# A change to a kernel

A Trainium2 kernel in raw Bass. Each change is traced through the code before it is run; then its result is given, and at the end why.

## The inputs

The reference program's inputs, by name, type and shape:

~~~text
x: float32 [64, 128, 256]
ctx_1024: float32 [64, 128, 256]
mask_Bx1x1xS2_if1: int32 [64, 1, 1, 128]
L0_xattn_W_Q: float32 [16, 256, 16]
L0_xattn_W_K: float32 [16, 256, 16]
L0_xattn_W_V: float32 [16, 256, 16]
L0_xattn_g_w: float32 [256, 256]
L0_xattn_g_b: float32 [256]
L0_xattn_out_w: float32 [256, 256]
L0_xattn_out_b: float32 [256]
L0_ffn_W_r: float32 [256, 256]
L0_ffn_W_k: float32 [256, 256]
L0_ffn_W_v: float32 [256, 256]
L0_ffn_mu_r: float32 [256]
L0_ffn_mu_k: float32 [256]
L1_xattn_Wq: float32 [256, 256]
L1_xattn_bq: float32 [256]
L1_xattn_Wk: float32 [256, 256]
L1_xattn_bk: float32 [256]
L1_xattn_Wv: float32 [256, 256]
L1_xattn_bv: float32 [256]
L1_xattn_Wo: float32 [256, 256]
L1_xattn_bo: float32 [256]
L1_ffn_w_gate: int32 [768, 256]
L1_ffn_w_up: int32 [768, 256]
L1_ffn_w_down: int32 [256, 768]
~~~

## The kernel

This version passes the check below. Parts that the changes do not touch are left out, as marked.

~~~python
from contextlib import ExitStack
import concourse.bass as bass
from concourse import mybir
P = 128
SEQ = 64
GS = 2
NG = SEQ // GS
D = 256
NC = D // P
H = 16
HD = D // H
HP = 2 * HD
PAIRS = H // 2
QUADS = H // 4
HID = 768
NHC = HID // P
EPS = 1e-5
NEWTON = 3
NEG = -1e9
F32 = mybir.dt.float32
F32R = mybir.dt.float32r
BF16 = mybir.dt.bfloat16
I32 = mybir.dt.int32
ALU = mybir.AluOpType
# ... lines 25 to 31 stand in the diff
if len(AB_ITEMS) % 2 or len(CD_ITEMS) % 2:
    raise ValueError("each ring bank has the same number of items in every iteration")
def later(it):
    return not (isinstance(it, int) and it == 0)
class Signal:
    def __init__(self, sem, per):
        self.sem, self.per = sem, per
    def after(self, it, count=None):
        return self.sem, it * self.per + (self.per if count is None else count)
class Ring:
    def __init__(self, banks, filled, drained, items):
        self.banks, self.filled_sems, self.drained_sems = banks, filled, drained
        n_banks = len(banks)
        self.where = {n: (i % n_banks, i // n_banks) for i, n in enumerate(items)}
        self.per = len(items) // n_banks
    def bank(self, name):
        return self.banks[self.where[name][0]]
    def reused(self, it, name):
        return later(it) or self.where[name][1] > 0
    def free(self, it, name):
        b, k = self.where[name]
        return self.drained_sems[b], it * self.per + k
    def full(self, it, name):
        b, k = self.where[name]
        return self.filled_sems[b], it * self.per + k + 1
    def read(self, it, name):
        b, k = self.where[name]
        return self.drained_sems[b], it * self.per + k + 1
    def filled(self, name):
        return self.filled_sems[self.where[name][0]]
    def drained(self, name):
        return self.drained_sems[self.where[name][0]]
def build(nc, io):
    ctx = ExitStack()
    with ctx:
        def sb(name, shape, dt=F32):
            return ctx.enter_context(nc.sbuf_tensor(name, shape, dt))
# ... lines 69 to 72 left out
        names = ["a_q", "a_q_rot", "a_k", "a_k_rot", "a_v", "a_gate", "a_out",
                 "b_r", "b_k", "b_v", "c_q", "c_k", "c_v", "c_out"]
# ... lines 75 to 77 left out
        W["d_down"] = (sb("d_down_hi", [P, NHC, D], F32R), sb("d_down_lo", [P, NHC, D], F32R))
# ... lines 79 to 93 left out
        COL = {"mu_r": 0, "mu_k": 2, "bq": 4, "bk": 6, "even": 8, "odd": 9}
# ... lines 95 to 105 left out
        class Chain:
            def __init__(self, n):
# ... lines 108 to 110 left out
                self.t2 = sb(f"{n}_t2", [P, 2 * D])
                self.qk = sb(f"{n}_qk", [P, 2, 2 * D])
                self.qv_hi = sb(f"{n}_qv_hi", [P, NC, GS, 2, P], F32R)
                self.qv_lo = sb(f"{n}_qv_lo", [P, NC, GS, 2, P], F32R)
                self.k_hi = sb(f"{n}_k_hi", [P, NC, GS * P], F32R)
                self.k_lo = sb(f"{n}_k_lo", [P, NC, GS * P], F32R)
                self.o_sb = [self.qk[:, 0, :], self.qk[:, 1, :] if n == "ab" else self.t2[:]]
# ... lines 118 to 124 left out
        AB, CD = Chain("ab"), Chain("cd")
        A0 = Norm("a0")
        products = [AB.t1[:], AB.t2[:]] + [AB.p[:, i].rearrange("p s a t -> p (s a t)") for i in range(2)]
# ... lines 128 to 143 left out
        r_cd = Ring(CD.ring, [sem("cd_filled0"), sem("cd_filled1")], [sem("cd_drained0"), sem("cd_drained1")], CD_ITEMS)
# ... lines 145 to 148 left out
        S = signals(
# ... lines 150 to 153 left out
            b_stats=2, b_aggr=2, b_small=2, b_rstd=1, b_xhat=2, b_d=1, b_xr=2, b_xk=2,
            b_xr_hi=1, b_xr_lo=1, b_xk_hi=1, b_xk_lo=1, b_relu=1, b_k2_hi=1, b_k2_lo=1, b_x2=1,
            mask_in=16, c_mask=1, c_kcols=1, c_stats=2, c_aggr=2, c_small=2, c_rstd=1, c_xhat=2, c_x_hi=1,
            c_k_hi=1, c_k_lo=1, c_kv=2, c_q_hi=NC, c_q_lo=1, c_qv_hi=2, c_qv_lo=2, c_xb=1,
            c_part0=NC, c_part1=NC, c_pv=PAIRS, c_osb=2, c_rz=2, c_y_hi=1,
            d_stats=2, d_aggr=2, d_small=2, d_rstd=1, d_xhat=2, d_x_hi=1,
            d_th=NHC, d_a=NHC, d_h_hi=NHC, d_h_lo=NHC, d_down=NHC, d_x4=1, out_done=16,
# ... lines 161 to 171 left out
        def flat(x):
            n = len(x.shape)
            names_ = "abcdef"[:n - 1]
            return x[:].rearrange("p " + " ".join(names_) + " -> p (" + " ".join(names_) + ")")
        def raw(x):
            return x.bitcast(F32)
# ... lines 178 to 180 left out
        stage = [AB.qk[:, 0], AB.qk[:, 1], CD.qk[:, 0], CD.qk[:, 1]]
        wf = [flat(AB.v)[:, 0:512], flat(AB.v)[:, 512:1024], flat(CD.p)[:, 0:512], flat(CD.p)[:, 512:1024]]
        SLOTS = len(stage)
# ... lines 184 to 187 left out
        places = [flat(CD.p)[:, 0:512], flat(CD.p)[:, 512:1024], CD.qk[:, 0], flat(CD.xb), CD.t1[:], CD.t2[:]]
        NPLACES = len(places)
        d_parts = []
        for n in ("d_gate", "d_up", "d_down"):
            src = io[n].rearrange("(c p) n -> p c n", p=P)
            for k in range(3):
                cut = (slice(None), slice(2 * k, 2 * k + 2)) if n == "d_down" else \
# ... lines 195 to 204 left out
        def _(sp):
# ... lines 206 to 210 left out
            def loads(u):
# ... lines 212 to 216 left out
                if later(u):
                    sp.wait_ge(*r_ab.full(u - 1, "ctx_T"))
# ... lines 219 to 231 left out
            for dst, src in ((rope[:], io["rope"]), (ident[:], io["ident"]),
# ... lines 233 to 235 left out
                             (CD.t2[:, 0:P], io["sel"][:, PAIRS * P:(PAIRS + 1) * P])):
                sp.dma_start(dst, src).then_inc(load, 16)
# ... lines 238 to 258 left out
        def _(pe):
# ... lines 260 to 294 left out
            def scores(ch, bank, p):
                for s in range(GS):
                    pe.matmul(bank[:, s * 256:(s + 1) * 256], rows_of(ch.k_hi, p, s), queries_of(ch.qv_hi, p, s),
                              start=(s == 0), stop=False, skip_group_check=True)
            def scores_lo(ch, bank, p, last):
                for s in range(GS):
                    pe.matmul(bank[:, s * 256:(s + 1) * 256], rows_of(ch.k_lo, p, s), queries_of(ch.qv_hi, p, s),
                              start=False, stop=False, skip_group_check=True)
                    ins = pe.matmul(bank[:, s * 256:(s + 1) * 256], rows_of(ch.k_hi, p, s), queries_of(ch.qv_lo, p, s),
# ... lines 304 to 340 left out
            def a_gate(u):
                bank = r_ab.bank("gate")
                if r_ab.reused(u, "gate"):
                    pe.wait_ge(*r_ab.free(u, "gate"))
                token_major(bank, "a_gate", AB.x_hi)
                ins = token_major_lo(bank, "a_gate", AB.x_lo)
                ins.then_inc(r_ab.filled("gate"), 1)
# ... lines 348 to 408 left out
            def a_y_T(u):
                bank = r_ab.bank("y_T")
                if r_ab.reused(u, "y_T"):
                    pe.wait_ge(*r_ab.free(u, "y_T"))
                pe.wait_ge(*S["a_yg"].after(u))
                transposes(bank, AB.t2[:]).then_inc(r_ab.filled("y_T"), 1)
            def a_out(u):
# ... lines 416 to 420 left out
                pe.wait_ge(*r_ab.read(u, "y_T"))
                ins = token_major_lo(bank, "a_out", AB.y[:, 1])
                ins.then_inc(r_ab.filled("out"), 1)
            def x1_T(u):
                bank = r_ab.bank("x1_T")
                if r_ab.reused(u, "x1_T"):
                    pe.wait_ge(*r_ab.free(u, "x1_T"))
                pe.wait_ge(*S["b_xhat"].after(u))
                transposes(bank, AB.t1[:]).then_inc(r_ab.filled("x1_T"), 1)
            def b_recept(u):
                bank = r_ab.bank("recept")
                if r_ab.reused(u, "recept"):
                    pe.wait_ge(*r_ab.free(u, "recept"))
                pe.wait_ge(*S["b_xr_hi"].after(u))
                token_major(bank, "b_r", AB.x_hi)
                pe.wait_ge(*S["b_xr_lo"].after(u))
                ins = token_major_lo(bank, "b_r", AB.x_lo)
                ins.then_inc(r_ab.filled("recept"), 1)
            def b_key(u):
                bank = r_ab.bank("key")
                if r_ab.reused(u, "key"):
                    pe.wait_ge(*r_ab.free(u, "key"))
                pe.wait_ge(*S["b_xk_hi"].after(u))
                channel_major(bank, (("b_k", 0), ("b_k", P)), AB.k_hi)
                pe.wait_ge(*S["b_xk_lo"].after(u))
                ins = channel_major_lo(bank, (("b_k", 0), ("b_k", P)), AB.k_lo)
                ins.then_inc(r_ab.filled("key"), 1)
            def b_mix(u):
                bank = r_ab.bank("mix")
                if r_ab.reused(u, "mix"):
                    pe.wait_ge(*r_ab.free(u, "mix"))
# ... lines 452 to 455 left out
                ins.then_inc(r_ab.filled("mix"), 1)
            def c_k(u):
                bank = r_ab.bank("c_k")
                if r_ab.reused(u, "c_k"):
                    pe.wait_ge(*r_ab.free(u, "c_k"))
                channel_major(bank, (("c_k", 0), ("c_k", P)), c_hi)
                ins = channel_major_lo(bank, (("c_k", 0), ("c_k", P)), c_lo)
                ins.then_inc(r_ab.filled("c_k"), 1)
            def c_v(u):
                bank = r_ab.bank("c_v")
                if r_ab.reused(u, "c_v"):
                    pe.wait_ge(*r_ab.free(u, "c_v"))
                token_major(bank, "c_v", c_hi)
                ins = token_major_lo(bank, "c_v", c_lo)
                ins.then_inc(r_ab.filled("c_v"), 1)
            def c_x_T(j):
# ... lines 472 to 477 left out
                transposes(bank, CD.qk[:, 0, :]).then_inc(r_early.filled("x_T"), 1)
# ... lines 479 to 487 left out
            def c_rough(j, p):
                bank = r_early.bank(f"rough{p}")
                if r_early.reused(j, f"rough{p}"):
                    pe.wait_ge(*r_early.free(j, f"rough{p}"))
                if p == 0:
                    pe.wait_ge(*S["c_q_hi"].after(j))
                    pe.wait_ge(*S["c_kv"].after(j))
                    pe.wait_ge(*S["c_mask"].after(j))
                c, g = p // 4, p % 4
                r = slice(32 * g, 32 * g + 32)
                ins = None
                for s in range(GS):
                    dst = bank[:, s * 256:(s + 1) * 256]
                    kv = CD.y[r, :, :, :].rearrange("p v c (s k) -> p v c s k", s=GS)[:, :, c, s, :]
                    pe.matmul(dst, q_hi[r, c, s * P:(s + 1) * P], kv, start=True, stop=False)
                    ins = pe.matmul(dst, sel[:, PAIRS, :], mask_add[:, s * P:(s + 1) * P].rearrange("r (o k) -> r o k", o=1)
                                    .broadcast_to([P, 2, P]), start=False, stop=True)
                ins.then_inc(r_early.filled(f"rough{p}"), 1)
# ... lines 506 to 535 left out
            def c_attend(j, p):
                pe.wait_ge(*r_cd.read(j, f"score{p}"))
                if p == 0:
                    pe.wait_ge(*r_ab.read(j, "c_v"))
# ... lines 540 to 544 left out
                attend(CD, p).then_inc(S["c_pv"].sem, 1)
# ... lines 546 to 551 left out
            def c_y_T(j):
                bank = r_cd.bank("y_T")
                if r_cd.reused(j, "y_T"):
                    pe.wait_ge(*r_cd.free(j, "y_T"))
                pe.wait_ge(*r_cd.read(j, "o_T0"))
                pe.wait_ge(*r_cd.read(j, "o_T1"))
                transposes(bank, CD.t1[:]).then_inc(r_cd.filled("y_T"), 1)
            def c_out(j):
# ... lines 560 to 564 left out
                pe.wait_ge(*r_cd.read(j, "y_T"))
# ... lines 566 to 573 left out
            def d_hidden(j, i):
                bank = r_cd.bank(f"hidden{i}")
                if r_cd.reused(j, f"hidden{i}"):
                    pe.wait_ge(*r_cd.free(j, f"hidden{i}"))
                if i == 0:
                    pe.wait_ge(*S["d_x_hi"].after(j))
                channel_major(bank, (("d_gate", i * P), ("d_up", i * P)), CD.x_hi)
                if i == 0:
                    pe.wait_ge(*r_cd.read(j, "x3_T"))
                ins = channel_major_lo(bank, (("d_gate", i * P), ("d_up", i * P)), CD.x_lo)
                ins.then_inc(r_cd.filled(f"hidden{i}"), 1)
            def d_down(j, i):
                acc = CD.o[:, 0:2, :, :].rearrange("p a b c -> p (a b c)")
                w_hi, w_lo = W["d_down"][0][:, i, :], W["d_down"][1][:, i, :]
                h_hi = CD.qv_hi[:, i % 2, 0, :, :].rearrange("p a b -> p (a b)")
                h_lo = CD.qv_lo[:, i % 2, 0, :, :].rearrange("p a b -> p (a b)")
                pe.wait_ge(*S["d_h_hi"].after(j, i + 1))
                for s in range(GS):
                    for w in (w_hi, w_lo):
                        pe.matmul(acc[:, s * D:(s + 1) * D], h_hi[:, s * P:(s + 1) * P], w,
                                  start=(i == 0 and s == 0 and w is w_hi), stop=False, skip_group_check=True)
                pe.wait_ge(*S["d_h_lo"].after(j, i + 1))
                for s in range(GS):
                    ins = pe.matmul(acc[:, s * D:(s + 1) * D], h_lo[:, s * P:(s + 1) * P], w_hi,
                                    start=False, stop=(i == NHC - 1), skip_group_check=True)
                ins.then_inc(S["d_down"].sem, 1)
            def body(u, j, i, n=None):
                ab, c, d = u is not None, j is not None, i is not None
                if ab:
                    a_q(u)
                    a_q_rot(u)
                    a_k(u)
                    a_k_rot(u)
                if d:
                    x3_T(i)
                if ab:
                    a_v(u)
                if d:
                    d_hidden(i, 0)
                    d_hidden(i, 1)
                for p in range(PAIRS):
                    if ab:
                        a_score(u, p)
# ... lines 617 to 624 stand in the diff
                        d_down(i, 1)
                    if d and p == 2:
                        d_hidden(i, 3)
                    if d and p == 3:
                        d_down(i, 2)
                    if c and p == 3:
                        c_q(j)
                    if d and p == 4:
                        d_hidden(i, 4)
                    if d and p == 5:
                        d_down(i, 3)
                    if c and p >= 4:
                        c_rough(j, p - 4)
                if ab:
                    a_attend(u, PAIRS - 1)
                if d:
                    d_hidden(i, 5)
                if c:
                    c_rough(j, 4)
                if ab:
                    a_o_T(u, 0)
                    a_o_T(u, 1)
                if d:
# ... lines 648 to 659 stand in the diff
                    c_k(u)
                if c:
                    c_max_T(j)
                for p in range(PAIRS + 1):
                    if c and p < PAIRS:
                        c_score(j, p)
                    if ab and p == 1:
# ... lines 667 to 684 stand in the diff
                    c_y_T(j)
                if n is not None:
                    x_T(n)
                    ctx_T(n)
                if c:
                    c_out(j)
            pe.wait_ge(load, 16 * NLOAD)
            pe.wait_ge(mask_prep, 4)
            pe.transpose(AB.ring[0][:, 0:SEQ], CD.t2[0:SEQ, 0:P], ident[0:SEQ, 0:SEQ])
            pe.transpose(AB.ring[0][:, SEQ:2 * SEQ], CD.t2[0:SEQ, P:2 * P], ident[0:SEQ, 0:SEQ]).then_inc(mask_T, 1)
            pe.wait_ge(w_lo_done[0], NW // 2)
            pe.wait_ge(w_lo_done[1], NW // 2)
            pe.wait_ge(dve_const, NDVE_CONST)
            pe.wait_ge(act_const, NACT_CONST)
            x_T(0)
            ctx_T(0)
            body(0, None, None, 1)
            pe.wait_ge(dw_lo_done, ND)
            body(1, 0, None, 2)
            with pe.Fori(2, NG - 1) as u:
                body(u, u - 1, u - 2, u + 1)
            body(NG - 1, NG - 2, NG - 3)
            body(None, NG - 1, NG - 2)
            body(None, None, NG - 1)
        @block.scalar
        def _(act):
            def ctx_hi(u):
                bank = r_ab.bank("ctx_T")
                act.wait_ge(*r_ab.full(u, "ctx_T"))
                act.activation(flat(c_hi), bank[:], ACT.Copy).then_inc(S["a_c_hi"].sem, 1)
            def x_hi(ring, it, item, dst, sig):
                bank = ring.bank(item)
                act.wait_ge(*ring.full(it, item))
                act.activation(flat(dst), bank[:], ACT.Copy).then_inc(S[sig].sem, 1)
            def values(u):
                bank = r_ab.bank("v")
                act.wait_ge(*r_ab.full(u, "v"))
                act.activation(AB.v[:, :, :, 0:HD].rearrange("p s h e -> p (s h) e"),
                                          bank[:].rearrange("p (a e) -> p a e", e=HD), ACT.Copy).then_inc(r_ab.drained("v"), 1)
            def by_parity(dst, src, par):
                return act.activation(dst[:].rearrange("p c s a t -> p (c s) a t")[:, :, par, :],
                                      src.rearrange("p (a t) -> p a t", t=P), ACT.Copy,
                                      scale=cols[:, COL["even"] + par:COL["even"] + par + 1])
            def a_qv_high(u):
                act.wait_ge(*S["a_qk"].after(u, 1))
                for par in range(2):
                    by_parity(AB.qv_hi, AB.qk[:, 0, :], par).then_inc(S["a_qv_hi"].sem, 1)
            def qv_high(j):
                act.wait_ge(*S["c_q_hi"].after(j))
                if later(j):
                    act.wait_ge(*S["d_down"].after(j - 1))
                for par in range(2):
                    by_parity(CD.qv_hi, raw(flat(q_hi)), par).then_inc(S["c_qv_hi"].sem, 1)
            def qv_low(j):
                act.wait_ge(*S["c_q_lo"].after(j))
                for par in range(2):
                    by_parity(CD.qv_lo, CD.qk[:, 0, :], par).then_inc(S["c_qv_lo"].sem, 1)
            def a_th(u):
                act.wait_ge(*r_ab.read(u, "gate"))
                act.wait_ge(*S["a_ssq"].after(u))
                act.activation(flat(AB.p[:, 1]), AB.t2[:], ACT.Tanh, scale=0.5).then_inc(S["a_th"].sem, 1)
            def a_k_hi(u):
                act.wait_ge(*S["a_qk"].after(u, 2))
                act.activation(flat(AB.k_hi), AB.qk[:, 1, :], ACT.Copy).then_inc(S["a_k_hi"].sem, 1)
# ... lines 749 to 752 left out
            def a_o(u, s):
                bank = r_ab.bank(f"o_T{s}")
                act.wait_ge(*r_ab.full(u, f"o_T{s}"))
# ... lines 756 to 761 left out
            def y_hi(ring, it, ch, n):
                bank = ring.bank("y_T")
                act.wait_ge(*ring.full(it, "y_T"))
                act.activation(flat(ch.y[:, 0]), bank[:], ACT.Copy).then_inc(S[n + "_y_hi"].sem, 1)
            def b_xs(u):
                bank = r_ab.bank("x1_T")
                act.wait_ge(*r_ab.full(u, "x1_T"))
                act.activation(xs[:, :, :, 1:P + 1].rearrange("p c s t -> p (c s) t"),
                                          bank[:].rearrange("p (a t) -> p a t", t=P), ACT.Copy).then_inc(r_ab.drained("x1_T"), 1)
            def b_xr_hi(u):
                act.wait_ge(*S["b_xr"].after(u))
                act.activation(flat(AB.x_hi), AB.t2[:], ACT.Copy).then_inc(S["b_xr_hi"].sem, 1)
            def b_xk_hi(u):
                act.wait_ge(*S["b_xk"].after(u))
                act.activation(flat(AB.k_hi), AB.qk[:, 0, :], ACT.Copy).then_inc(S["b_xk_hi"].sem, 1)
            def b_th(u):
                bank = r_ab.bank("recept")
                act.wait_ge(*r_ab.full(u, "recept"))
                act.wait_ge(*S["b_xr_lo"].after(u))
                act.activation(AB.t2[:], bank[:], ACT.Tanh, scale=0.5).then_inc(r_ab.drained("recept"), 1)
            def b_relu(u):
                bank = r_ab.bank("key")
                act.wait_ge(*r_ab.full(u, "key"))
                act.activation(AB.qk[:, 1, :], bank[:], ACT.Relu).then_inc(S["b_relu"].sem, 1)
            def b_k2_hi(u):
                act.wait_ge(*r_ab.read(u, "key"))
                act.activation(flat(AB.y[:, 0]), AB.t1[:], ACT.Copy).then_inc(S["b_k2_hi"].sem, 1)
            def plus_bias(ring, j, item, slot, col):
                bank = ring.bank(item)
                act.wait_ge(*ring.full(j, item))
                for m in range(NC):
                    ins = act.activation(CD.qk[:, slot, m * 256:(m + 1) * 256], bank[:, m * 256:(m + 1) * 256],
                                         ACT.Identity, bias=col[:, m:m + 1])
                ins.then_inc(ring.drained(item), 1)
            def c_k_hi(j):
                act.wait_ge(*r_ab.read(j, "c_k"))
                act.activation(flat(CD.k_hi), CD.qk[:, 1, :], ACT.Copy).then_inc(S["c_k_hi"].sem, 1)
            def c_q_hi(j):
                bank = r_early.bank("q")
                act.wait_ge(*r_early.full(j, "q"))
# ... lines 802 to 804 left out
            def c_mT(j):
                bank = r_cd.bank("max_T")
                act.wait_ge(*r_cd.full(j, "max_T"))
                act.activation(flat(m_T), bank[:].bitcast(BF16)[:, 0:GS * 2 * P], ACT.Copy).then_inc(r_cd.drained("max_T"), 1)
            def c_exp(j, p):
                bank = r_cd.bank(f"score{p}")
                act.wait_ge(*r_cd.full(j, f"score{p}"))
# ... lines 812 to 815 left out
                if p >= 2:
                    act.wait_ge(*S["c_pv"].after(j, p - 1))
# ... lines 818 to 821 left out
            def d_th(j, i):
                bank = r_cd.bank(f"hidden{i}")
                act.wait_ge(*r_cd.full(j, f"hidden{i}"))
                act.activation(CD.t1[:, (i % 2) * 256:(i % 2) * 256 + 256], bank[:, 0:256], ACT.Tanh,
                               scale=0.5 / 127.0).then_inc(S["d_th"].sem, 1)
            def d_h_hi(j, i):
                act.wait_ge(*r_cd.read(j, f"hidden{i}"))
                if i >= 2:
                    act.wait_ge(*S["d_down"].after(j, i - 1))
                act.activation(flat(CD.qv_hi[:, i % 2, 0]), CD.t2[:, (i % 2) * 256:(i % 2) * 256 + 256],
# ... lines 832 to 839 left out
            def body(u, j, i, n=None):
# ... lines 841 to 866 left out
                    c_q_hi(j)
                if ab:
                    osb(AB, "a", u, 0)
                if not later(u if ab else 1):
                    for k in range(4, ND):
                        d_weight_hi(k)
                if c:
                    plus_bias(r_early, j, "q", 0, bq4)
                if d:
                    d_th(i, 4)
                    d_h_hi(i, 4)
                if ab:
                    osb(AB, "a", u, 1)
                if d:
                    d_th(i, 5)
                    d_h_hi(i, 5)
                if ab:
                    a_o(u, 0)
                    a_o(u, 1)
                    a_sq(u, 0)
                    a_sq(u, 1)
                if c:
                    qv_high(j)
                    qv_low(j)
                if ab:
                    a_th(u)
                    plus_bias(r_ab, u, "c_k", 1, cols[:, COL["bk"]:COL["bk"] + 2])
                if c:
                    c_mT(j)
                for p in range(PAIRS):
                    if c:
                        c_exp(j, p)
                    if ab and p == 1:
                        y_hi(r_ab, u, AB, "a")
                    if ab and p == 5:
                        b_xs(u)
# ... lines 903 to 916 stand in the diff
                if n is not None:
                    first_his(n)
            for i, n in enumerate(names):
                act.wait_ge(w_ready, i + 1)
                act.activation(flat(W[n][0]), wf[i % SLOTS], ACT.Copy).then_inc(w_hi_done, 1)
            act.wait_ge(load, 16 * NLOAD)
            act.wait_ge(mask_T, 1)
            for i in range(2):
                act.activation(key_tab[:, :, i], AB.ring[0][:, i * SEQ:(i + 1) * SEQ], ACT.Copy).then_inc(act_const, 1)
            act.activation(bq4[:], cols[:, COL["bq"]:COL["bq"] + 2], ACT.Copy, scale=0.25).then_inc(act_const, 1)
            act.wait_ge(act_const, NACT_CONST)
            first_his(0)
            act.wait_ge(v_zero, 1)
            body(0, None, None, 1)
            act.wait_ge(dw_lo_done, ND)
            body(1, 0, None, 2)
            with act.Fori(2, NG - 1) as u:
                body(u, u - 1, u - 2, u + 1)
            body(NG - 1, NG - 2, NG - 3)
            body(None, NG - 1, NG - 2)
            body(None, None, NG - 1)
        @block.vector
        def _(dve):
            def stats(nm, it, n, x):
                for s in range(GS):
                    dve.bn_stats(nm.stats[:, s, :], x[:, s, :]).then_inc(S[n + "_stats"].sem, 1)
                for s in range(GS):
                    dve.wait_ge(*S[n + "_stats"].after(it, s + 1))
                    apart(dve)
                    dve.bn_aggr(nm.mv[:, s, :], nm.stats[:, s, :]).then_inc(S[n + "_aggr"].sem, 1)
            def low(ring, it, item, sig, lo, hi):
                bank = ring.bank(item)
                dve.wait_ge(*ring.full(it, item))
                dve.wait_ge(*S[sig].after(it))
                dve.tensor_tensor(lo, bank[:], raw(hi), ALU.subtract).then_inc(ring.drained(item), 1)
            def table(i):
                return rope[:, i:i + 1, :].broadcast_to([P, 2 * GS, P])
            def rows(x):
                return x.rearrange("p (a t) -> p a t", t=P)
            def a_gate(u):
                bank = r_ab.bank("gate")
                dve.wait_ge(*r_ab.full(u, "gate"))
                dve.tensor_tensor(AB.t2[:].rearrange("p (s n) -> p s n", s=GS), bank[:].rearrange("p (s n) -> p s n", s=GS),
                                             bias[:, 0:1, :].broadcast_to([P, GS, D]), ALU.add).then_inc(r_ab.drained("gate"), 1)
            def a_sg(u):
                dve.wait_ge(*S["a_th"].after(u))
                dve.scalar_tensor_tensor(flat(sg), flat(AB.p[:, 1]), 1.0, AB.t2[:], ALU.add, ALU.mult).then_inc(S["a_sg"].sem, 1)
            def a_rotate(u, i):
                item = ("q", "q_rot", "k", "k_rot")[i]
                bank = r_ab.bank(item)
                dve.wait_ge(*r_ab.full(u, item))
                dve.tensor_tensor(rows(products[i]), rows(bank[:]), table(i), ALU.mult).then_inc(r_ab.drained(item), 1)
            def a_qv_low(u):
                for par in range(2):
                    dve.wait_ge(*S["a_qv_hi"].after(u, par + 1))
                    dve.scalar_tensor_tensor(AB.qv_lo[:].rearrange("p c s a t -> p (c s) a t")[:, :, par, :],
                                             rows(AB.qk[:, 0, :]), cols[:, COL["even"] + par:COL["even"] + par + 1],
                                             raw(AB.qv_hi[:]).rearrange("p c s a t -> p (c s) a t")[:, :, par, :],
                                             ALU.mult, ALU.subtract).then_inc(S["a_qv_lo"].sem, 1)
            def c_values(u):
                bank = r_ab.bank("c_v")
                dve.wait_ge(*r_ab.full(u, "c_v"))
                if later(u):
                    dve.wait_ge(*r_cd.full(u - 1, "o_T1"))
                dve.tensor_tensor(CD.v[:, :, :, 0:HD], bank[:].rearrange("p (s h e) -> p s h e", s=GS, e=HD),
                                             bias[:, 2:3, :].rearrange("p o (h e) -> p o h e", e=HD).broadcast_to([P, GS, H, HD]),
                                             ALU.add).then_inc(r_ab.drained("c_v"), 1)
            def k_low(ch, it, n):
                dve.wait_ge(*S[n + "_k_hi"].after(it))
                dve.tensor_tensor(flat(ch.k_lo), ch.qk[:, 1, :], raw(flat(ch.k_hi)), ALU.subtract).then_inc(S[n + "_k_lo"].sem, 1)
            def a_decay(u, p):
                bank = r_ab.bank(f"score{p}")
                dve.wait_ge(*r_ab.full(u, f"score{p}"))
                if p >= 2:
                    dve.wait_ge(*S["a_pv"].after(u, p - 1))
                dve.tensor_tensor(AB.p[:, p % 2].rearrange("k s a q -> k s (a q)"),
                                             bank[:].rearrange("k (s n) -> k s n", s=GS),
                                             decay[:, 2 * p:2 * p + 2, :].rearrange("k (o a) q -> k o (a q)", o=1).broadcast_to([P, GS, 2 * P]),
                                             ALU.mult).then_inc(r_ab.drained(f"score{p}"), 1)
            def heads(bank):
                return bank[:].rearrange("p (h e) -> p h e", e=HP)[:, :, 0:HD]
            def a_ssq(u, s):
                dve.wait_ge(*S["a_sq"].after(u, s + 1))
                dve.tensor_reduce(ssq[:, s, :], flat(AB.p[:, 1])[:, s * D:(s + 1) * D].rearrange("p (h e) -> p h e", e=HD),
                                  AX_X, ALU.add).then_inc(S["a_ssq"].sem, 1)
            def a_y(u, s):
                dve.wait_ge(*r_ab.read(u, f"o_T{s}"))
                dve.wait_ge(*S["a_grstd"].after(u))
                dve.tensor_tensor(flat(AB.p[:, 0])[:, s * D:(s + 1) * D].rearrange("p (h e) -> p h e", e=HD),
                                  AB.t1[:, s * D:(s + 1) * D].rearrange("p (h e) -> p h e", e=HD),
                                  gn_rstd[:, s, :].rearrange("p (h o) -> p h o", o=1).broadcast_to([P, H, HD]),
                                  ALU.mult).then_inc(S["a_y"].sem, 1)
            def a_yg(u, s):
                dve.wait_ge(*S["a_y"].after(u, s + 1))
                dve.wait_ge(*S["a_sg"].after(u))
                dve.tensor_tensor(AB.t2[:, s * D:(s + 1) * D], flat(AB.p[:, 0])[:, s * D:(s + 1) * D], sg[:, s, :],
                                  ALU.mult).then_inc(S["a_yg"].sem, 1)
            def residual(ring, it, ch, n):
                bank = ring.bank("out")
                dve.wait_ge(*ring.full(it, "out"))
                dve.wait_ge(*S[n + "_xb"].after(it))
                dve.tensor_tensor(flat(ch.xb), bank[:], flat(ch.xb), ALU.add).then_inc(ring.drained("out"), 1)
            def b_shift(u):
                dve.wait_ge(*r_ab.read(u, "x1_T"))
                now = xs[:, :, :, 1:P + 1].rearrange("p c s t -> p (c s) t")
# ... lines 1022 to 1037 stand in the diff
                dve.wait_ge(*S["b_relu"].after(u))
                dve.tensor_tensor(AB.t1[:], bank[:], AB.qk[:, 1, :], ALU.mult).then_inc(r_ab.drained("key"), 1)
            def b_k2_lo(u):
                dve.wait_ge(*S["b_k2_hi"].after(u))
                dve.tensor_tensor(flat(AB.y[:, 1]), AB.t1[:], raw(flat(AB.y[:, 0])), ALU.subtract).then_inc(S["b_k2_lo"].sem, 1)
            def b_mixed(u):
                bank = r_ab.bank("mix")
                dve.wait_ge(*r_ab.full(u, "mix"))
                dve.wait_ge(*r_ab.read(u, "recept"))
                dve.scalar_tensor_tensor(flat(AB.p[:, 0]), AB.t2[:], 1.0, bank[:], ALU.add, ALU.mult).then_inc(r_ab.drained("mix"), 1)
            def b_x2(u):
                dve.wait_ge(*r_ab.read(u, "mix"))
                if later(u):
                    dve.wait_ge(*S["c_xb"].after(u - 1))
                    dve.wait_ge(*S["c_xhat"].after(u - 1))
                dve.tensor_tensor(flat(x2), flat(AB.xb), flat(AB.p[:, 0]), ALU.add).then_inc(S["b_x2"].sem, 1)
            def c_masks(j):
                dve.wait_ge(*S["mask_in"].after(j))
                dve.tensor_scalar(mask_add[:], mask_row[:], 0.0, NEG, ALU.is_equal, ALU.mult).then_inc(S["c_mask"].sem, 1)
                dve.tensor_copy(kcols[:], key_tab[:, seqs(j), :]).then_inc(S["c_kcols"].sem, 1)
            def c_kv(j):
                dve.wait_ge(*r_ab.read(j, "c_k"))
                for par in range(2):
                    dve.tensor_scalar(flat(CD.y[:, par]), CD.qk[:, 1, :], cols[:, COL["even"] + par:COL["even"] + par + 1],
                                      None, ALU.mult).then_inc(S["c_kv"].sem, 1)
            def c_max(j, p):
                bank = r_early.bank(f"rough{p}")
                dve.wait_ge(*r_early.full(j, f"rough{p}"))
                dve.tensor_reduce(mx[:, p, :, :].rearrange("q s a -> q (s a)"),
                                             bank[:].rearrange("q (a k) -> q a k", k=P), AX_X, ALU.max).then_inc(r_early.drained(f"rough{p}"), 1)
            def c_parts(j):
                dve.wait_ge(*r_early.read(j, f"rough{PAIRS - 1}"))
                parts_ = mx_parts[:].rearrange("q s a g r -> q (s a) g r")
                for c in range(NC):
                    m = mx[:, 4 * c:4 * c + 4, :, :].rearrange("q g s a -> q (s a) g")
                    dve.tensor_copy(parts_[:, :, :, c], m).then_inc(S["c_part0"].sem, 1)
                for c in range(NC):
                    m = mx[:, 4 * c:4 * c + 4, :, :].rearrange("q g s a -> q (s a) g")
                    dve.wait_ge(*S["c_part0"].after(j, c + 1))
                    dve.tensor_tensor(parts_[:, :, :, NC + c], m, parts_[:, :, :, c], ALU.subtract).then_inc(S["c_part1"].sem, 1)
            def c_y(j, s):
                bank = r_cd.bank(f"o_T{s}")
                dve.wait_ge(*r_cd.full(j, f"o_T{s}"))
# ... lines 1081 to 1085 left out
            def d_h(j, i):
                bank = r_cd.bank(f"hidden{i}")
                dve.wait_ge(*r_cd.full(j, f"hidden{i}"))
# ... lines 1089 to 1094 left out
                dve.tensor_tensor(CD.t2[:, half_], bank[:, 256:512], CD.t1[:, half_], ALU.mult).then_inc(r_cd.drained(f"hidden{i}"), 1)
            def d_x4(j):
                dve.wait_ge(*S["d_down"].after(j))
# ... lines 1098 to 1107 left out
            def body(u, j, i, n=None):
# ... lines 1109 to 1151 left out
                        d_h(i, 4)
                    if c and p >= 4:
                        c_max(j, p - 4)
                if not later(u if ab else 1):
                    dve.wait_ge(dw_staged[1], 16 * (ND - NPLACES))
                    for k in range(NPLACES, ND):
                        d_weight(k)
                if d:
                    d_h(i, 5)
                if c:
                    c_max(j, 4)
                    c_max(j, 5)
                if ab:
                    a_ssq(u, 0)
                    a_ssq(u, 1)
                if c:
                    c_max(j, 6)
                if d:
                    d_x4(i)
                if ab:
                    a_gate(u)
                if c:
                    c_max(j, 7)
                    c_parts(j)
                if ab:
                    a_sg(u)
                    a_y(u, 0)
                    a_y(u, 1)
                    a_yg(u, 0)
                    a_yg(u, 1)
                if ab:
                    low(r_ab, u, "y_T", "a_y_hi", flat(AB.y[:, 1]), flat(AB.y[:, 0]))
                    residual(r_ab, u, AB, "a")
                    dve.wait_ge(*r_ab.read(u, "out"))
                    stats(AB.norm, u, "b", AB.xb)
                if n is not None:
# ... lines 1188 to 1194 stand in the diff
                    c_y(j, 0)
# ... lines 1196 to 1202 stand in the diff
                    low(r_cd, j, "y_T", "c_y_hi", flat(CD.y[:, 1]), flat(CD.y[:, 0]))
                if n is not None:
                    low(r_ab, n, "x_T", "a_x_hi", flat(AB.x_lo), flat(AB.x_hi))
                if ab:
                    b_x2(u)
                if n is not None:
                    low(r_ab, n, "ctx_T", "a_c_hi", flat(c_lo), flat(c_hi))
            dve.memset(half[:], -0.5).then_inc(dve_const, 1)
            dve.memset(one_half[:], 1.5).then_inc(dve_const, 1)
            dve.memset(CD.v[:], 0.0).then_inc(dve_const, 1)
            dve.wait_ge(dve_const, 3)
            dve.memset(CD.v[:, :, :, HD:HD + 1], 1.0).then_inc(dve_const, 1)
            dve.memset(xs[:, :, :, 0:1], 0.0).then_inc(dve_const, 1)
            dve.memset(mask_row[:], 1).then_inc(dve_const, 1)
            dve.memset(mx_parts[:], 0.0).then_inc(dve_const, 1)
            def weight(i):
                dve.wait_ge(w_staged[i % SLOTS], 16 * (i // SLOTS + 1))
                if i >= SLOTS:
                    dve.wait_ge(w_lo_done[i % 2], (i - SLOTS) // 2 + 1)
                n, src, dst = names[i], stage[i % SLOTS], wf[i % SLOTS]
                if n == "a_v":
                    per_head = src.rearrange("p (h e) -> p h e", e=HD)
                    dve.tensor_reduce(head_mean[:, :], per_head, AX_X, ALU.add).then_inc(w_centred, 1)
                    dve.wait_ge(w_centred, 1)
                    dve.tensor_scalar(head_mean[:], head_mean[:], 1.0 / HD, None, ALU.mult).then_inc(w_centred, 1)
                    dve.wait_ge(w_centred, 2)
                    dve.tensor_tensor(dst.rearrange("p (h e) -> p h e", e=HD), per_head,
                                      head_mean[:].rearrange("p (h o) -> p h o", o=1).broadcast_to([P, NC * H, HD]),
                                      ALU.subtract).then_inc(w_ready, 1)
                else:
                    dve.tensor_scalar(dst, src, SCALES.get(n, 1.0), None, ALU.mult).then_inc(w_ready, 1)
            def weight_lo(i):
                hi, lo = W[names[i]]
                dve.wait_ge(w_hi_done, i + 1)
                dve.tensor_tensor(flat(lo), wf[i % SLOTS], raw(flat(hi)), ALU.subtract).then_inc(w_lo_done[1], 1)
            for i in range(SLOTS):
# ... lines 1239 to 1253 left out
            dve.tensor_copy(sel[:, PAIRS, :], CD.t2[:, 0:P]).then_inc(dve_const, 1)
            dve.wait_ge(dve_const, NDVE_CONST)
            m01, add = CD.t2[0:SEQ, 0:P], CD.t2[0:SEQ, P:2 * P]
# ... lines 1257 to 1276 left out
        def _(pool):
            def norm(nm, it, n, x, dst):
# ... lines 1279 to 1286 left out
                for s in range(GS):
                    pool.tensor_scalar(dst[:, s * D:(s + 1) * D], x[:, s, :], nm.negmean[:, s:s + 1], nm.rstd[:, s:s + 1],
# ... lines 1289 to 1297 left out
            def a_rotated(u, i):
                pool.wait_ge(*r_ab.read(u, ("q_rot", "k_rot")[i]))
                pool.wait_ge(*r_ab.read(u, ("q", "k")[i]))
                pool.tensor_tensor(AB.qk[:, i, :], products[2 * i], products[2 * i + 1], ALU.add).then_inc(S["a_qk"].sem, 1)
            def c_q_lo(j):
                pool.wait_ge(*S["c_q_hi"].after(j))
                pool.wait_ge(*r_early.read(j, "q"))
                pool.tensor_tensor(CD.qk[:, 0, :], CD.qk[:, 0, :], raw(flat(q_hi)), ALU.subtract).then_inc(S["c_q_lo"].sem, 1)
# ... lines 1306 to 1323 left out
            def d_h_lo(j, i):
                pool.wait_ge(*S["d_h_hi"].after(j, i + 1))
                half_ = slice((i % 2) * 256, (i % 2) * 256 + 256)
                pool.tensor_tensor(flat(CD.qv_lo[:, i % 2, 0]), CD.t2[:, half_], raw(flat(CD.qv_hi[:, i % 2, 0])),
                                   ALU.subtract).then_inc(S["d_h_lo"].sem, 1)
            def d_weight_lo(k):
                hi, lo, _src, place = d_parts[k]
                pool.wait_ge(dw_hi_done, k + 1)
                pool.tensor_tensor(lo, place, raw(hi), ALU.subtract).then_inc(dw_lo_done, 1)
            def body(u, j, i, n=None):
# ... lines 1334 to 1344 left out
                if c:
                    norm(CD.norm, j, "c", x2, CD.qk[:, 0, :])
# ... lines 1347 to 1366 left out
            for i in range(0, NW, 2):
                hi, lo = W[names[i]]
                pool.wait_ge(w_hi_done, i + 1)
                pool.tensor_tensor(flat(lo), wf[i % SLOTS], raw(flat(hi)), ALU.subtract).then_inc(w_lo_done[0], 1)
# ... lines 1371 to 1411 left out
def kernel(**inputs):
# ... lines 1413 to 1423 left out
    arrays = {
# ... lines 1425 to 1430 left out
        "c_q": turned(i["L1_xattn_Wq"]), "c_k": turned(i["L1_xattn_Wk"]), "c_v": turned(i["L1_xattn_Wv"]),
# ... lines 1432 to 1434 left out
        "d_gate": turned(i["L1_ffn_w_gate"]), "d_up": turned(i["L1_ffn_w_up"]), "d_down": turned(i["L1_ffn_w_down"]),
# ... lines 1436 to 1443 left out
~~~

## The check

Each version is built for the chip and then run in the instruction-level simulator with its race detector on. The run must end, and the outputs must be finite and agree with the reference within bounds. A version can fail by a data race, a semaphore race, a deadlock, NaN or inf, wrong values, a read of memory that it has not written, or a refusal by the build. The simulator fills memory that was never written with NaN and refuses most reads of bytes that still belong to an earlier tile. The race detector takes semaphore waits and drains, with what follows from them, as order. Queue order serves between TensorE's matmuls and transposes, except in the row-tile case below; on another engine it does not order a compute instruction's write after an earlier compute instruction's read, whatever the distance. It also counts as data races, when nothing orders them, two engines on one PSUM bank and 32-partition quadrant, reads included; two matmuls from different row tiles of one tiling mode into one bank and quadrant; and two Pool instructions in which different Q7 cores both read or both write the same 16 partitions, the cores being counted from each operand's start partition. A wait on an engine's compute instruction covers its earlier compute instructions. Most reads of SBUF or PSUM bytes last written under another tensor's name are refused, padding included.

## Change 1, to the kernel above

~~~diff
--- before.py
+++ after.py
@@ -25,7 +25,7 @@
 ACT = mybir.ActivationFunctionType
 AX_X = mybir.AxisListType.X
 AB_ITEMS = (["x_T", "ctx_T", "q", "q_rot", "k", "k_rot", "v"] + [f"score{p}" for p in range(PAIRS)]
-            + ["o_T0", "o_T1", "gate", "c_k", "y_T", "out", "x1_T", "recept", "key", "c_v", "mix"])
+            + ["o_T0", "o_T1", "gate", "c_k", "y_T", "out", "x1_T", "c_v", "key", "recept", "mix"])
 CD_ITEMS = (["max_T"] + [f"score{p}" for p in range(PAIRS)] + ["o_T0", "o_T1", "y_T", "out", "x3_T"]
             + [f"hidden{i}" for i in range(NHC)])
 EARLY_ITEMS = ["x_T", "q"] + [f"rough{p}" for p in range(PAIRS)]
@@ -617,8 +617,8 @@
                     if ab and p > 0:
                         a_attend(u, p - 1)
                     if d and p == 0:
+                        d_hidden(i, 2)
                         d_down(i, 0)
-                        d_hidden(i, 2)
                     if c and p == 1:
                         c_x_T(j)
                     if d and p == 1:
@@ -648,12 +648,12 @@
                     d_down(i, 4)
                 if c:
                     c_rough(j, 5)
+                if d:
+                    d_down(i, 5)
+                if c:
+                    c_rough(j, 6)
                 if ab:
                     a_gate(u)
-                if d:
-                    d_down(i, 5)
-                if c:
-                    c_rough(j, 6)
                 if c:
                     c_rough(j, 7)
                 if ab:
@@ -667,18 +667,18 @@
                         a_y_T(u)
                     if ab and p == 2:
                         a_out(u)
+                    if ab and p == 7:
+                        c_v(u)
                     if c and p > 0:
                         c_attend(j, p - 1)
                     if ab and p == 5:
                         x1_T(u)
                 if ab:
+                    b_key(u)
                     b_recept(u)
-                    b_key(u)
                 if c:
                     c_o_T(j, 0)
                     c_o_T(j, 1)
-                if ab:
-                    c_v(u)
                 if ab:
                     b_mix(u)
                 if c:
@@ -903,14 +903,13 @@
                     if c and p == 5:
                         osb(CD, "c", j, 0)
                 if ab:
+                    b_xk_hi(u)
                     b_xr_hi(u)
-                    b_xk_hi(u)
                 if c:
                     osb(CD, "c", j, 1)
                 if ab:
+                    b_relu(u)
                     b_th(u)
-                if ab:
-                    b_relu(u)
                     b_k2_hi(u)
                 if c:
                     y_hi(r_cd, j, CD, "c")
@@ -1022,16 +1021,17 @@
                 before = xs[:, :, :, 0:P].rearrange("p c s t -> p (c s) t")
                 dve.tensor_tensor(rows(AB.t1[:]), now, before, ALU.subtract).then_inc(S["b_d"].sem, 1)
                 dve.wait_ge(*S["b_d"].after(u))
-                for dst, mu, sig in ((AB.t2[:], "mu_r", "b_xr"), (AB.qk[:, 0, :], "mu_k", "b_xk")):
+                for dst, mu, sig in ((AB.qk[:, 0, :], "mu_k", "b_xk"), (AB.t2[:], "mu_r", "b_xr")):
                     for c in range(NC):
                         dve.scalar_tensor_tensor(rows(dst)[:, GS * c:GS * c + GS, :], rows(AB.t1[:])[:, GS * c:GS * c + GS, :],
                                                  cols[:, COL[mu] + c:COL[mu] + c + 1], xs[:, c, :, 0:P],
                                                  ALU.mult, ALU.add).then_inc(S[sig].sem, 1)
-            def b_lows(u):
+            def b_xk_lo(u):
+                dve.wait_ge(*S["b_xk_hi"].after(u))
+                dve.tensor_tensor(flat(AB.k_lo), AB.qk[:, 0, :], raw(flat(AB.k_hi)), ALU.subtract).then_inc(S["b_xk_lo"].sem, 1)
+            def b_xr_lo(u):
                 dve.wait_ge(*S["b_xr_hi"].after(u))
                 dve.tensor_tensor(flat(AB.x_lo), AB.t2[:], raw(flat(AB.x_hi)), ALU.subtract).then_inc(S["b_xr_lo"].sem, 1)
-                dve.wait_ge(*S["b_xk_hi"].after(u))
-                dve.tensor_tensor(flat(AB.k_lo), AB.qk[:, 0, :], raw(flat(AB.k_hi)), ALU.subtract).then_inc(S["b_xk_lo"].sem, 1)
             def b_k2(u):
                 bank = r_ab.bank("key")
                 dve.wait_ge(*r_ab.full(u, "key"))
@@ -1188,7 +1188,9 @@
                     first_stats(n)
                 if ab:
                     b_shift(u)
-                    b_lows(u)
+                    b_xk_lo(u)
+                    c_values(u)
+                    b_xr_lo(u)
                 if ab:
                     b_k2(u)
                 if c:
@@ -1196,7 +1198,6 @@
                     c_y(j, 1)
                 if ab:
                     b_k2_lo(u)
-                    c_values(u)
                 if ab:
                     b_mixed(u)
                 if c:
~~~

### Trace

1. The hunks, in order.
 - `AB_ITEMS`: `c_v` and `recept` swap places. This touches the AB ring banks and the `filled`/`drained` counts.
 - TensorE loop, p == 0: `d_hidden(i, 2)` goes ahead of `d_down(i, 0)`.
 - TensorE: `d_down(i, 5)` and `c_rough(j, 6)` go ahead of `a_gate(u)`.
 - TensorE second loop: `c_v(u)` moves to p == 7, `b_key` goes ahead of `b_recept`, and the old `c_v(u)` after `c_o_T` is removed.
 - ScalarE: `b_xk_hi` before `b_xr_hi`, and `b_relu` before `b_th`.
 - VectorE `b_shift`: `AB.qk[:, 0, :]` (`b_xk`) is written before `AB.t2` (`b_xr`).
 - `b_lows` is split into `b_xk_lo` and `b_xr_lo`.
 - VectorE body: `c_values(u)` now sits between those two, ahead of `b_k2` and `c_y`; its old place after `b_k2_lo` is removed.

2. Ring numbers. AB_ITEMS has 7 + 8 + 11 = 26 items. The constructor of `r_ab` is left out, but the guard `len(AB_ITEMS) % 2` speaks of two banks, giving 13 items per bank. The tail is now out 20 (bank 0, k 10), x1_T 21 (bank 1, k 10), c_v 22 (bank 0, k 11), key 23 (bank 1, k 11), recept 24 (bank 0, k 12), mix 25 (bank 1, k 12).

3. Does TensorE fill in that order? In the second loop `y_T` comes at p = 1, `out` at p = 2, `x1_T` at p = 5 and `c_v` at p = 7, then `b_key`, `b_recept`, `b_mix`. That is 19, 20, 21, 22, 23, 24, 25, so each filled count names the right item.

4. Does the earlier `d_hidden(i, 2)` wait on something behind it? CD_ITEMS has 1 + 8 + 5 + 6 = 20 items, and `r_cd` has two filled semaphores, so 10 per bank. hidden0 is item 14 (bank 0, k 7) and hidden2 is item 16 (bank 0, k 8). Its free wait needs hidden0 drained by `d_h(i, 0)`. The printed waits there are on `r_cd.full`, and ScalarE's `d_th` waits only on that fill. `d_h_hi` asks for `d_down` only when `i >= 2`, so hidden0 needs no `d_down` of its own trip. Some lines of `d_h` are left out, and nothing printed makes a cycle.

5. Does `d_down(i, 5)` ahead of `a_gate(u)` close a loop? It waits for `d_h_hi` count 6. ScalarE issues `d_h_hi(i, 5)` before `a_o` and `a_th`, so it does not sit behind the gate. VectorE issues `d_h(i, 5)` ahead of `d_x4(i)` and `a_gate(u)`. `c_rough(j, 6)` needs earlier rough banks drained, and `c_max(j, 4)` and `c_max(j, 5)` come before the gate on VectorE too. This closes.

6. The key/recept swap on the data side. `b_key` waits for `b_xk_hi` and `b_xk_lo`, whose producers now come first on both engines. `b_shift` writes `AB.qk[:, 0, :]` and raises `b_xk` by 2, and `b_xk_hi` waits for both. `b_relu` writes `AB.qk[:, 1, :]`, a different half from what `b_xk_lo` reads. `b_th` overwrites `AB.t2` only after `act.wait_ge(*S["b_xr_lo"].after(u))`, so the read of t2 in `b_xr_lo` is covered. No access here is left open.

7. Trip u = 0. `b_recept(0)`: `reused` is true because k = 12, and the wait is for drained[0] >= 12. The twelfth drain of bank 0 is `c_values(0)`. `later(0)` is false there, so it waits only for `c_v(0)` full, filled at p = 7. The loop `range(PAIRS + 1)` does reach 7 with ab set. Before it on VectorE come `b_shift` and `b_xk_lo`, which need ScalarE's `b_xs` and `b_xk_hi`. Those follow x1_T, so trip 0 gets through.

8. Trip `body(1, 0, None, 2)`. `b_recept(1)` executes `pe.wait_ge(*r_ab.free(u, "recept"))`, that is drained[0] >= 13 + 12 = 25. Can another drain supply the 25th? Before c_v, bank 0 in trip 1 holds items 0, 2, 4, ..., 20, which are 11, giving 13 + 11 = 24. The next trip's `x_T(2)` is issued later on TensorE, behind `b_recept(1)`. Only `c_values(1)` gives 25.

9. What does `c_values(1)` wait for? Its lines are `dve.wait_ge(*r_ab.full(u, "c_v"))`, met at p = 7, and then `if later(u): dve.wait_ge(*r_cd.full(u - 1, "o_T1"))`. `later(1)` is true. o_T1 is item 10 of the CD ring: bank 0, k 5, so the wait is filled[0] of the CD ring >= 0 * 10 + 6 = 6.

10. Who gives the sixth fill? Bank 0 of the CD ring in j = 0 has max_T, score1, score3, score5 and score7, which are 5. The sixth is o_T1, filled by `c_o_T(j, 1)`. Its body is left out, but by the ring's own count no earlier item can supply the sixth. The printed TensorE order is `b_key(u)`, `b_recept(u)`, then `c_o_T(j, 0)` and `c_o_T(j, 1)`.

11. Does the order of waits leave a way out? TensorE stands at `b_recept(1)` until `c_values(1)` drains bank 0. VectorE stands in `c_values(1)` until `c_o_T(0, 1)` has filled, and that instruction is behind `b_recept(1)` in the same TensorE stream. The waits are `pe.wait_ge` and `dve.wait_ge` in their own streams, so neither is passed over. The Trainium skill gives TensorE a reorder only for pulling weight loads ahead, while matmuls stay in program order. The same skill's PSUM page calls the VectorE queue strict FIFO. Before the change, `c_v(u)` followed both `c_o_T` calls and recept did not depend on its drain, so this edge is new.

12. Could a race or a NaN be met sooner? The earlier `c_values` write to `CD.v` is held behind the o_T1 fill, after all attends of j, so it is not a race; it is the blocked instruction. Trip 0 only reorders operations whose semaphores are printed above.

13. Forecast: `body(0, ...)` completes. In trip u = 1, on any schedule, TensorE waits for AB drained[0] = 25 and VectorE waits for CD filled[0] = 6, each needing the other. The engines stop for ever. The other moved calls show nothing that comes earlier.

Verdict before the run: it deadlocks (chance of passing: 2 in 100).

### Result

The version deadlocked.

~~~text
DeadlockException: Deadlock detected!
simulate(): machine quiescent with 7 timeline(s) still parked — deadlock:
  Core 0: PE waits for ACT, ACT waits for PE.
  The program has branches, so an instruction said to be still to come may never run.
  Core 0: PE is stuck at I-936 (EventSemaphore, just before kernel.py:276): ab_drained0 (Sem102) is 24 and must be >= 25. ACT I-3129 (Activation, kernel.py:781) would add 1, but comes 1 instruction after I-3128, where ACT is stuck; 27 more instructions would add to it.
  Core 0: ACT is stuck at I-3128 (EventSemaphore, just before kernel.py:781): ab_filled0 (Sem100) is 25 and must be >= 26. PE I-949 (Matmult, kernel.py:281) would add 1, but comes 12 instructions after I-936, where PE is stuck; 26 more instructions would add to it.
  Core 0: DVE is stuck at I-3975 (TensorTensor, kernel.py:980): cd_filled0 (Sem104) is 5 and must be >= 6. PE I-961 (Matmult, kernel.py:320) would add 1, but comes 22 instructions after I-936, where PE is stuck; 34 more instructions would add to it.
  Core 0: SP is stuck at I-5253 (FusedRegOps, just before kernel.py:226): d_x4 (Sem190) is 0 and must be >= 1. DVE I-4253 (TensorScalarPtr, kernel.py:1100) would add 1, but comes 126 instructions after I-3975, where DVE is stuck; 3 more instructions would add to it.
  Core 0: PL is stuck at I-4932 (EventSemaphore, just before kernel.py:1282): d_aggr (Sem180) is 0 and must be >= 2. DVE I-4038 (BNStatsAggregate, kernel.py:945) would add 1, but comes 30 instructions after I-3975, where DVE is stuck; 7 more instructions would add to it.
~~~

## Trying a fix

Steps 8 to 11 found it: PE lacks ab_drained0 25, which DVE's parked `c_values(1)` must supply, while cd_filled0 stays at 5. The ACT line, ab_filled0 25 of 26, is `b_th(1)` awaiting the blocked `b_recept`. `c_o_T(j, 1)` must precede `b_recept(u)`; `c_v` stays early.

~~~diff
--- before.py
+++ after.py
@@ -676,9 +676,9 @@
                 if ab:
                     b_key(u)
-                    b_recept(u)
                 if c:
                     c_o_T(j, 0)
                     c_o_T(j, 1)
                 if ab:
+                    b_recept(u)
                     b_mix(u)
                 if c:
~~~

`c_o_T(0, 1)` supplies cd_filled0 6, `c_values(1)` the 25th drain, and `b_recept(1)` then the fill for `b_th`. AB fills keep the order c_v, key, recept, mix. `osb(CD, "c", j, 1)` precedes `b_relu` and `b_th` on ScalarE, so no new cycle shows. The `AB.t1` write in `b_k2` is covered through `b_xk_lo`, which follows both `b_shift` products. The left-out waits of `osb` and `c_o_T`, and a race that the deadlock hid, remain the risk. Chance of passing: 88 in 100.

The patched version passed the check.

The pass confirms that `c_o_T(j, 1)` ahead of `b_recept(u)` ends the deadlock (the patched version was not run on a chip). The patch cures the fault. It keeps the early `c_v` and key before recept, but puts recept's matmuls behind both `c_o_T` calls and whatever they wait for, where the kernel and change 1 issued them first. The forecast leaned on left-out waits of `osb` and `c_o_T`. No run tested the other hunks alone.

## Why change 1 failed

An engine cannot reach an increment behind its own unmet wait; the rule comes from the in-order streams in the code. Before the change `c_v(u)` followed both `c_o_T` calls and came after recept in the ring, so recept's `free` wait did not count the `c_values` drain of its own trip. A chip would hang too, since the Trainium skill on debugging hangs lists unsatisfiable semaphore waits as a cause (not run).

The trace in hindsight. The forecast was right, and steps 8 to 11 decided it. Step 2 inferred two AB banks from the guard, because the constructor of `r_ab` is left out; the count of 25 in the message bears it out. Step 10 relied on the left-out body of `c_o_T`; the message agrees, placing the missing fill at a later TensorE matmul. The trace did not list ScalarE among the stuck engines, though its wait follows from the same stop. The doubt of step 4 about left-out lines is settled by the patched version, which keeps that move and the one of step 5 and passes.

To carry over. When ring items are reordered, recompute which drain each `free` wait now needs, and check that the engine giving that drain does not itself wait, at or before that drain, directly or through another engine, for something issued behind the waiting instruction on the first engine.
